# A change to a kernel

A Trainium2 kernel in raw Bass. Each change is traced through the code before it is run; then its result is given, and at the end why.

## The inputs

The reference program's inputs, by name, type and shape:

~~~text
x: float32 [128, 32, 256]
ctx_1024: float32 [128, 257, 256]
L0_xattn_Wq: float32 [256, 256]
L0_xattn_bq: float32 [256]
L0_xattn_Wk: float32 [256, 256]
L0_xattn_bk: float32 [256]
L0_xattn_Wv: float32 [256, 256]
L0_xattn_bv: float32 [256]
L0_xattn_Wo: float32 [256, 256]
L0_xattn_bo: float32 [256]
L0_attn_w_Q: float32 [256, 256]
L0_attn_w_K: float32 [256, 256]
L0_attn_w_V: float32 [256, 256]
L0_ffn_router_w: float32 [8, 256]
L0_ffn_w_gate: float32 [8, 512, 256]
L0_ffn_w_up: float32 [8, 512, 256]
L0_ffn_w_down: float32 [8, 256, 512]
L1_xattn_Wq: float32 [256, 256]
L1_xattn_Wo: float32 [256, 256]
L1_attn_W_qkv: float32 [256, 3072]
L1_attn_W_out: float32 [1024, 256]
L1_ffn_weight: float32 [256, 256]
~~~

## The kernel

This version passes the check below. Parts that the changes do not touch are left out, as marked.

~~~python
from contextlib import ExitStack
import numpy as np
import concourse.bass as bass
from concourse import mybir
F32 = mybir.dt.float32
F32R = mybir.dt.float32r
BF16 = mybir.dt.bfloat16
U32 = mybir.dt.uint32
I32 = mybir.dt.int32
ALU = mybir.AluOpType
ACT = mybir.ActivationFunctionType
AX_X = mybir.AxisListType.X
P = 128
B, T, D = 128, 32, 256
S = 257
S_EVEN = S + 1
KD = D // P
H = 16
BPG = P // T
G = B * T // P
GPS = 4
SB = -(-S // 32)
SP = SB * 32
SG = G // GPS
# ... lines 25 to 28 left out
E, HID = 8, 512
KH = HID // P
W_GATE = KD * HID
W_EXPERT = 2 * W_GATE + KH * D
# ... lines 33 to 36 left out
READY = B - 25
D1 = 64
F1 = H * D1
QK, W_TILES = 2 * F1 // P, 3
LAST = G - GPS
BIT_UNITS = [range(g, g + GPS) for g in range(0, LAST, GPS)] + [range(g, g + 1) for g in range(LAST, G)]
# ... lines 43 to 56 left out
    def at(self, *event):
        assert self.events[self.raised] == event, (self.name, self.events[self.raised], event)
        self.raised += 1
        return self.sem, self.by
class Engine:
    def __init__(self, do):
        self.do, self.seen = do, {}
    def wait_ge(self, count, *event):
        value = count.value[event]
        if self.seen.get(count.name, 0) < value:
            self.do.wait_ge(count.sem, value)
            self.seen[count.name] = value
# ... lines 69 to 74 left out
        before, self.emptied[slot] = self.emptied[slot], (count, *event)
# ... lines 76 to 82 left out
        self.stats, self.aggr = (count(f"{name}_{n}", grid(tags, range(SG), range(GPS))) for n in ("stats", "aggr"))
        self.var, self.rstd, self.xn = (count(f"{name}_{n}", grid(tags, range(SG))) for n in ("var", "rstd", "xn"))
        self.mean, self.shift = (count(f"{name}_{n}", grid(on_act, range(SG))) for n in ("mean", "shift"))
        self.T = count(f"{name}_T", grid(tags, range(SG), range(KD)))
class Signals:
    def __init__(self, nc, stack):
# ... lines 89 to 128 left out
        self.s_v = count("s_v", grid(("s1",), g, half))
        self.s_score, self.s_max, self.s_shift, self.s_exp, self.s_probT, self.s_inv, self.s_pv, self.s_out = (
            count("s_" + n, grid(SELF, g)) for n in ("score", "max", "shift", "exp", "probT", "inv", "pv", "out"))
# ... lines 132 to 152 left out
        blocks = range(SG * QK)
        self.r_qkv_ps = count("r_qkv_ps", [event for n in range(1 - GPS, G) for event in [
            *[("qk", m) for m in range((n + GPS - 1) * GPS, (n + GPS) * GPS) if m in blocks], *[("v", n, c) for c in half if n >= 0]]])
        self.r_w, self.r_rot = count("r_w", grid(blocks)), count("r_rot", grid(blocks))
        self.r_moved = [count(f"r_moved{i}", grid(blocks[i::W_TILES], range(2)), 16) for i in range(W_TILES)]
        self.s_masked = count("s_masked", grid(g))
        self.a_hi, self.a_lo = (count("a_" + n, grid(g, (1, 0))) for n in ("hi", "lo"))
        self.a_o_ps, self.s_x1 = count("a_o_ps", grid(g)), count("s_x1", grid(g))
        self.bit_w_in, self.bit_w, self.bit_sum = count("bit_w_in", [()], 16), count("bit_w", grid(range(6))), count("bit_sum", [()])
        self.bit_stats, self.bit_aggr, self.bit_T, self.bit_zT, self.bit_y_ps, self.bit_x = (
            count("bit_" + n, grid(g)) for n in ("stats", "aggr", "T", "zT", "y_ps", "x"))
# ... lines 164 to 168 left out
        self.stored = count("stored", grid(units), 16)
# ... lines 170 to 178 left out
def split_product(pe, out, lhs, rhs, pieces):
    steps = []
# ... lines 181 to 183 left out
    for n, (a, b) in enumerate(steps):
        last = pe.do.matmul(out, a, b, start=n == 0, stop=n == len(steps) - 1)
# ... lines 186 to 191 left out
class Weight(Split):
# ... lines 193 to 197 left out
        self.columns = int(np.prod(shape[1:])) // len(stages)
    def load(self, sp):
        for i, stage in enumerate(self.stages):
            sp.do.dma_start(stage[:, 0:self.columns], self.dram[:, i * self.columns:(i + 1) * self.columns]).then_inc(
                *self.s.w_in[self.tag, self.name].at(i))
    def split_hi(self, act, *some):
        for i, stage in enumerate(self.stages):
# ... lines 205 to 208 left out
            act.do.activation(self.hi[:, c], stage[:, 0:self.columns], ACT.Copy).then_inc(*self.s.w_hi.at(self.tag, self.name, i))
    def split_lo(self, dve, *some):
        for i, stage in enumerate(self.stages):
# ... lines 212 to 216 left out
            dve.do.tensor_tensor(self.lo[:, c], stage[:, 0:self.columns], self.hi[:, c].bitcast(F32), ALU.subtract).then_inc(
                *self.s.w_lo.at(self.tag, self.name, i))
    def await_split(self, pe):
        last = len(self.stages) - 1
        pe.wait_ge(self.s.w_hi, self.tag, self.name, last)
        pe.wait_ge(self.s.w_lo, self.tag, self.name, last)
    def part(self, k, c0, c1):
        return self.pair(lambda t: t[:, k * self.width + c0:k * self.width + c1])
class LayerNorm:
    def __init__(self, nc, stack, s, tag, X, consts, dest, buffers=1, on_act=False, tiles=None, held=1):
        self.s, self.tag, self.X, self.consts, self.dest, self.held = s, tag, X, consts, dest, held
        self.c, self.on_act = s.norms[tag], on_act
        t = tiles or (lambda n, shape: stack.enter_context(nc.sbuf_tensor(f"ln_{n}_{tag}", shape, F32)))
        self.stats = t("stats", [P, GPS, 6])
# ... lines 231 to 235 left out
        self.xn = [t(f"xn{i}", [P, GPS, D]) for i in range(buffers)]
    def rows(self, i):
        return self.xn[i % len(self.xn)][:, :, :]
    def own(self, i):
        return slice(i % self.held * GPS, (i % self.held + 1) * GPS)
    def take_stats(self, dve, i, j):
        c, tag, own = self.c, self.tag, self.own(i)
        dve.do.bn_stats(self.stats[:, j, :], self.X[:, GPS * i + j, :]).then_inc(*c.stats.at(tag, i, j))
        dve.wait_ge(c.stats, tag, i, j)
        dve.do.bn_aggr(self.mv[:, own.start + j, :], self.stats[:, j, :]).then_inc(*c.aggr.at(tag, i, j))
        if j == GPS - 1:
            dve.wait_ge(c.aggr, tag, i, j)
            if self.on_act and i >= self.held:
                dve.wait_ge(c.xn if self.held > 1 else c.shift, tag, i - self.held)
            dve.do.tensor_scalar(self.var[:, own], self.mv[:, own, 1], LN_EPS, None, ALU.add).then_inc(*c.var.at(tag, i))
            if self.on_act:
                dve.do.tensor_scalar(self.minus_mean[:, own], self.mv[:, own, 0], -1.0, None, ALU.mult).then_inc(*c.mean.at(tag, i))
    def root(self, pool, i):
        c, tag, own = self.c, self.tag, self.own(i)
        pool.wait_ge(c.var, tag, i)
        if self.on_act and i >= self.held:
            pool.wait_ge(c.xn, tag, i - self.held)
        pool.do.tensor_tensor(self.rstd[:, own], self.var[:, own], self.consts["minus_half"][:, :], ALU.pow).then_inc(*c.rstd.at(tag, i))
        if self.on_act:
            pool.wait_ge(c.rstd, tag, i)
            pool.wait_ge(c.mean, tag, i)
            pool.do.tensor_tensor(self.shift[:, own], self.minus_mean[:, own], self.rstd[:, own], ALU.mult).then_inc(*c.shift.at(tag, i))
    def scale(self, dve, i):
        c, tag, first = self.c, self.tag, self.own(i).start
        dve.wait_ge(c.rstd, tag, i)
        if i >= len(self.xn):
            dve.wait_ge(c.T, tag, i - len(self.xn), KD - 1)
# ... lines 268 to 271 left out
        ins.then_inc(*c.xn.at(tag, i))
    def scale_on_act(self, act, i, some=range(GPS)):
        c, tag, first = self.c, self.tag, self.own(i).start
        act.wait_ge(c.shift, tag, i)
        if i >= len(self.xn):
            act.wait_ge(c.T, tag, i - len(self.xn), KD - 1)
        for j in some:
            n = first + j
            ins = act.do.activation(self.rows(i)[:, j, :], self.X[:, GPS * i + j, :], ACT.Identity, bias=self.shift[:, n:n + 1],
                                    scale=self.rstd[:, n:n + 1])
        if some[-1] == GPS - 1:
            ins.then_inc(*c.xn.at(tag, i))
    def turn_to(self, pe, i, k, bank, emptied):
        pe.wait_ge(self.c.xn, self.tag, i)
# ... lines 286 to 290 left out
    def turn(self, pe, i, k, ring):
        bank, emptied = ring.take(("xT", i, k), self.s.xT_lo, self.tag, i, k)
        self.turn_to(pe, i, k, bank, emptied)
    def at(self, t, i, k):
        return t[:, k, :] if t.shape[2] == GPS * P else t[:, k, i * GPS * P:(i + 1) * GPS * P]
# ... lines 296 to 308 left out
class Gates:
# ... lines 310 to 336 left out
        at = (KD * e + k % KD) * HID
# ... lines 338 to 341 left out
    def fetch(self, sp, w, e):
        sp.wait_ge(self.s.gate_left, N_SPLIT - 1, "lo")
        begin, down, end = e * W_EXPERT, e * W_EXPERT + 2 * W_GATE, (e + 1) * W_EXPERT
        sp.do.dma_start(w[:, begin:down], self.lo_out[:, 2 * e * W_GATE:2 * (e + 1) * W_GATE]).then_inc(*self.s.e_in.at(e, "lo"))
        sp.do.dma_start(w[:, down:end], self.experts[e][:, 2 * W_GATE:]).then_inc(*self.s.e_in.at(e, "others"))
# ... lines 347 to 349 left out
class Ready:
    END = 229344
    def __init__(self, nc, s, X, consts, mats):
# ... lines 353 to 358 left out
        def part(at, size, k):
# ... lines 360 to 371 left out
    def turn(self, pe, k, banks):
        bank, emptied = banks.take(("ready", k), self.s.t_xT, 0, k)
        self.ln.turn_to(pe, 0, k, bank, emptied)
    def keep_turned(self, act, k, banks):
        act.wait_ge(self.ln.c.T, "s0", 0, k)
        act.do.activation(self.xT[:, k, :], banks["ready", k][:, :], ACT.Copy).then_inc(*self.s.t_xT.at(0, k))
# ... lines 378 to 386 left out
        for begin, end in ((0, self.EARLY * KD * S), (2 * ctx + y + 6 * wide, 2 * ctx + y + 6 * wide + KD * D)):
# ... lines 388 to 412 left out
class CrossAttention:
    def __init__(self, nc, stack, s, tag, X, ctx, consts, mats, biases, first, share=None, y_out=None, x_left=None, gates=None, opening=None, ready=None):
        self.s, self.tag, self.X, self.ctx, self.consts, self.biases, self.first = s, tag, X, ctx, consts, biases, first
# ... lines 416 to 451 left out
        self.banks = Ring([stack.enter_context(nc.psum_tensor(f"ps_{i}_{tag}", [P, 512], F32)) for i in range(3)])
# ... lines 453 to 550 left out
    def tensor(self, pe):
        s, tag, w, banks = self.s, self.tag, self.w, self.banks
# ... lines 553 to 570 left out
        def project_v(b, j):
            bank, emptied = banks.take(("v", b, j), s.v, tag, b, j)
            pe.wait_ge(s.ctx_hi, tag, b)
            pe.wait_ge(s.ctx_lo, tag, b)
            pe.wait_ge(s.pad, tag)
            w["v"].await_split(pe)
            if emptied:
                pe.wait_ge(*emptied)
            split_product(pe, bank[:, 0:S_EVEN], lambda k: w["v"].part(k, j * P, (j + 1) * P),
                          lambda k: self.ctxT[b % 3].pair(lambda t: t[:, k, 0:S_EVEN]), KD).then_inc(*s.v_ps.at(b, j))
        def scores(b):
# ... lines 582 to 608 left out
        def project_out(a):
# ... lines 610 to 661 left out
        s, tag, banks = self.s, self.tag, self.banks
# ... lines 663 to 753 left out
    def vector(self, dve):
        s, tag, banks = self.s, self.tag, self.banks
        def find_max(b, half):
# ... lines 757 to 760 left out
            dve.do.tensor_reduce(self.neg_max[b % 2][:, r], self.ps[:, r, 0:S], AX_X, ALU.max, negate=True).then_inc(
# ... lines 762 to 804 left out
        def add_out(g):
            dve.wait_ge(s.o_ps, tag, g // 2)
            dve.do.tensor_tensor(self.X[:, g, :], self.X[:, g, :], banks["o", g][:, 0:D], ALU.add).then_inc(*s.x_out.at(tag, g))
# ... lines 808 to 851 left out
        for i in range(B + self.lag + 4):
# ... lines 853 to 900 left out
            if self.ready and 0 <= i - READY < (SG - 1) * GPS:
                group, of = divmod(i - READY, GPS)
# ... lines 903 to 975 left out
class SelfSoftmax:
# ... lines 977 to 982 left out
    def scores(self, pe, g, q_k):
        s, R = self.s, self.order.R
        if g:
            pe.wait_ge(s.s_masked, g - 1)
        for heads, q, k in q_k(g):
            for b in range(BPG):
                for r in range(R):
                    ins = pe.do.matmul(self.score[b * T:(b + 1) * T, r, heads, :], q(b, r), k(b, r), start=True, stop=True)
        ins.then_inc(*s.s_score.at("s1", g))
    def mask(self, dve, g):
        s, t, e = self.s, self.t, g % 2
        shifted = t["shifted"][0][:, :]
        dve.wait_ge(s.s_score, "s1", g)
        if g:
            dve.wait_ge(s.s_exp, "s1", g - 1)
        for r in range(self.order.R):
            ins = dve.do.scalar_tensor_tensor(out=self.cell(shifted)[:, r], in0=self.score[:, r], scalar=self.scale,
                                              in1=self.bound.unsqueeze(1).to_broadcast([P, self.order.NH, T]), op0=ALU.mult, op1=ALU.min)
        ins.then_inc(*s.s_masked.at(g))
# ... lines 1002 to 1018 stand in the diff
        dve.wait_ge(s.s_exp, "s1", g)
        dve.do.reciprocal(t["inv"][e][:, :], t["sums"][e][:, :]).then_inc(*s.s_inv.at("s1", g))
        dve.wait_ge(s.s_inv, "s1", g)
        dve.do.tensor_tensor(by_head(t["prob"][0][:, :]), by_head(t["prob"][0][:, :]),
                             t["inv"][e][:, :].unsqueeze(2).to_broadcast([P, H, T]), ALU.mult).then_inc(*s.s_even.at(g))
        dve.wait_ge(s.s_even, g)
        if g >= 2:
            dve.wait_ge(s.s_pv, "s1", g - 2)
        dve.do.transpose(t["probT"][e][:, :], t["prob"][0][:, :]).then_inc(*s.s_probT.at("s1", g))
    def weigh(self, pe, g, out, v, dv):
        s, probT = self.s, self.t["probT"][g % 2]
        pe.wait_ge(s.s_probT, "s1", g)
        for n in range(H // 2):
# ... lines 1032 to 1038 left out
        ins.then_inc(*s.s_pv.at("s1", g))
# ... lines 1040 to 1047 left out
        self.end = nc.sbuf_base + E * W_EXPERT * 4
        self.tile = stack.enter_context(nc.sbuf_tensor("w_moe", [P, E * W_EXPERT], F32))
    def place(self, name, shape):
        at, self.free = self.free, self.free + -(-int(np.prod(shape[1:])) * 4 // 32) * 32
        assert self.free <= self.end
        return self.nc.alloc_sbuf_tensor_at(name, shape, F32, offset=at)
class SelfAttention0:
    def __init__(self, nc, stack, s, X, consts, ready, w):
        self.s, self.X, self.consts = s, X, consts
# ... lines 1057 to 1068 left out
        self.add = [sb(f"add{i}", [P, D]) for i in range(2)]
# ... lines 1070 to 1084 left out
    def turn(self, pe, i, k, banks):
        bank, emptied = banks.take(("xT", i, k), self.s.t_xT, i, k)
        self.ln.turn_to(pe, i, k, bank, emptied)
    def keep_turned(self, act, i, k, banks):
        act.wait_ge(self.ln.c.T, "s0", i, k)
        if i >= 2:
            act.wait_ge(self.s.t_ps["v"], "s0", i - 2, KD - 1)
        act.do.activation(self.xT[i % 2][:, k, :], banks["xT", i, k][:, :], ACT.Copy).then_inc(*self.s.t_xT.at(i, k))
# ... lines 1093 to 1123 left out
    def scores(self, pe, g):
# ... lines 1125 to 1138 left out
    def find_max(self, dve, g):
# ... lines 1140 to 1142 left out
        dve.do.tensor_reduce(self.neg_max[e][:, :, :], src, AX_X, ALU.max, negate=True).then_inc(*s.s_max.at("s0", g))
        if g >= 2:
            dve.wait_ge(s.s_exp, "s0", g - 2)
# ... lines 1146 to 1148 left out
    def exponent(self, act, g):
        s, e = self.s, g % 2
        act.wait_ge(s.s_shift, "s0", g)
        if g >= 2:
            act.wait_ge(s.s_probT, "s0", g - 2)
        act.do.activation(self.prob[e][:, :, :, :], self.shifted[e][:, :, :, :], ACT.Exp).then_inc(*s.s_exp.at("s0", g))
    def turn_prob(self, dve, g):
        s, e = self.s, g % 2
        flat = lambda t: t[:, :, :, :].rearrange("p r b k -> p (r b k)")
        dve.wait_ge(s.s_exp, "s0", g)
# ... lines 1159 to 1161 left out
    def weigh(self, pe, g):
# ... lines 1163 to 1173 left out
    def normalise(self, dve, g):
# ... lines 1175 to 1180 left out
        dve.do.tensor_tensor(self.add[e][:, :].rearrange("p (h d) -> p h d", d=XD), src[:, :, 0:XD],
                             self.inv[e][:, :].unsqueeze(2).to_broadcast([P, H, XD]), ALU.mult).then_inc(*s.s_out.at("s0", g))
    def add_out(self, pool, g):
        pool.wait_ge(self.s.s_out, "s0", g)
        pool.do.tensor_tensor(self.X[:, g, :], self.X[:, g, :], self.add[g % 2][:, :], ALU.add).then_inc(*self.s.s_x0.at(g))
class Router:
    def __init__(self, nc, stack, s, X, consts, mats, kept, xn_out, x_left):
        self.s, self.X, self.consts, self.mats, self.kept, self.xn_out, self.x_left = s, X, consts, mats, kept, xn_out, x_left
# ... lines 1189 to 1196 left out
        self.top, self.which, self.which_f = sb("top", [P, GPS, 8]), sb("which", [P, GPS, 8], U32), sb("which_f", [P, GPS, 2])
# ... lines 1198 to 1200 left out
    def leave_rows(self, sp, i):
        g = slice(i * GPS, (i + 1) * GPS)
        sp.wait_ge(self.s.s_x0, i * GPS + GPS - 1)
        sp.wait_ge(self.ln.c.xn, "moe", i)
# ... lines 1205 to 1207 left out
    def scale(self, act, i):
        if i >= 2:
            act.wait_ge(self.s.xn_left[i % 2], i - 2, "xn")
        self.ln.scale_on_act(act, i)
    def turn(self, pe, i, k, banks):
        bank, emptied = banks.take(("rows", i, k), self.s.m_xT, i, k)
        self.ln.turn_to(pe, i, k, bank, emptied)
    def keep_turned(self, act, i, k, banks):
        act.wait_ge(self.ln.c.T, "moe", i, k)
        if i >= 2:
            act.wait_ge(self.s.logit_ps, i - 2)
        act.do.activation(self.xT[i % 2][:, k, :], banks["rows", i, k][:, :], ACT.Copy).then_inc(*self.s.m_xT.at(i, k))
# ... lines 1220 to 1232 left out
    def exponent(self, act, i):
        act.wait_ge(self.s.route, i, 2)
        act.do.activation(self.prob[:, :, :], self.logit[:, :, :], ACT.Exp).then_inc(*self.s.route_exp.at(i))
    def shift(self, dve, i, banks):
# ... lines 1237 to 1241 left out
        dve.do.tensor_reduce(self.stat[:, 0, :], logit, AX_X, ALU.max, negate=True).then_inc(*s.route.at(i, 1))
# ... lines 1243 to 1245 left out
    def choose(self, dve, i):
# ... lines 1247 to 1250 left out
        dve.do.tensor_reduce(self.stat[:, 1, :], self.prob[:, :, :], AX_X, ALU.add).then_inc(*s.route.at(i, 3))
# ... lines 1252 to 1263 left out
        dve.do.tensor_tensor(self.stat[:, 2, :], self.top[:, :, 0], self.top[:, :, 1], ALU.add).then_inc(*s.route.at(i, 8))
# ... lines 1265 to 1314 left out
class SelfAndRouter:
# ... lines 1316 to 1319 left out
        self.banks = Ring([stack.enter_context(nc.psum_tensor(f"ps_{i}_s0", [P, 512], F32)) for i in range(2)])
        assert nc.sbuf_base <= ready.limit
    def steps(self):
        for g in range(G + 2 * GPS - 1):
            i, j = g // GPS, g % GPS
            now = g if g < G else None
            after = i + 1 if i + 1 < SG else None
            rows = i - 1 if 0 <= i - 1 < SG else None
            routed = i - 2 if 0 <= i - 2 < SG else None
            yield g, now, j, after, rows, routed
    def sync(self, sp):
# ... lines 1331 to 1333 left out
        for g, now, j, after, rows, routed in self.steps():
# ... lines 1335 to 1348 left out
        for i in range(2):
            sp.wait_ge(self.s.xn_left[i], SG - 2 + i, "xn")
    def tensor(self, pe):
        a, router, banks = self.self, self.router, self.banks
# ... lines 1353 to 1355 left out
        for g, now, j, after, rows, routed in self.steps():
# ... lines 1357 to 1380 left out
        a, router, banks = self.self, self.router, self.banks
# ... lines 1382 to 1386 left out
        for g, now, j, after, rows, routed in self.steps():
# ... lines 1388 to 1407 left out
        a, router, banks = self.self, self.router, self.banks
# ... lines 1409 to 1415 left out
        for g, now, j, after, rows, routed in self.steps():
# ... lines 1417 to 1451 left out
        for g, now, j, after, rows, routed in self.steps():
# ... lines 1453 to 1458 left out
class Experts:
# ... lines 1460 to 1490 left out
        self.banks = Ring([ps(str(i)) for i in range(4)])
# ... lines 1492 to 1494 left out
    def tensor(self, pe):
        s, banks = self.s, self.banks
# ... lines 1497 to 1560 left out
        for t in range(N_TILES + 1):
            before = base
# ... lines 1563 to 1574 left out
        s, banks = self.s, self.banks
# ... lines 1576 to 1602 left out
    def vector(self, dve):
        s, banks = self.s, self.banks
        def prefix(shift, n, *name):
            now, moved = slice(E, 2 * E), slice(E - shift, 2 * E - shift)
            dve.do.tensor_tensor(self.ends[1 - n][:, now], self.ends[n][:, now], self.ends[n][:, moved], ALU.add).then_inc(
                *s.plan.at(*name))
            dve.wait_ge(s.plan, *name)
        def plan():
# ... lines 1611 to 1628 left out
            dve.do.tensor_reduce(self.slot[:, :], self.at_own[:, :, :, :].rearrange("p n g e -> p (n g) e"), AX_X, ALU.add).then_inc(
# ... lines 1630 to 1638 left out
        def plan_experts():
# ... lines 1640 to 1643 left out
            dve.do.tensor_reduce(self.owner[:, :], self.passed[:, :, :], AX_X, ALU.add).then_inc(*s.plan.at("owner"))
# ... lines 1645 to 1662 left out
        def decode():
# ... lines 1664 to 1672 left out
            dve.wait_ge(s.plan, "second")
# ... lines 1674 to 1708 left out
    def gpsimd(self, pool):
        s = self.s
        def fetch(t):
            pool.wait_ge(s.plan, "from_token")
            for i in range(2):
                pool.wait_ge(s.xn_left[i], SG - 2 + i, "xn")
# ... lines 1715 to 1733 left out
class BitLinear:
    def __init__(self, nc, stack, s, X, consts, weight, banks, out):
        self.s, self.X, self.consts, self.weight, self.banks, self.out = s, X, consts, weight, banks, out
# ... lines 1737 to 1742 left out
        self.stats, self.mv = sb("stats", [P, G, 6]), sb("mv", [P, G, 2])
        self.var, self.rstd, self.minus_mean, self.shift, self.top, self.inv, self.back = (
            sb(n, [P, G]) for n in ("var", "rstd", "minus_mean", "shift", "top", "inv", "back"))
        self.xn = [sb(f"xn{i}", [P, GPS, D]) for i in range(2)]
        self.zT = [sb(f"zT{i}", [P, D], BF16) for i in range(3)]
# ... lines 1748 to 1763 stand in the diff
        if emptied:
            pe.wait_ge(*emptied)
        pe.do.matmul(bank[:, 0:1], self.consts["ones"][:, :], self.row[:, :], start=True, stop=True).then_inc(*self.s.bit_sum.at())
    def sum_rows(self, dve):
        dve.wait_ge(self.s.bit_w_in)
        dve.do.tensor_reduce(self.row[:, :], self.w32[:, :], AX_X, ALU.add, apply_absolute_value=True).then_inc(*self.s.bit_w.at(0))
# ... lines 1770 to 1782 left out
    def take_stats(self, dve, g):
        s = self.s
        dve.wait_ge(s.s_x1, g)
        dve.do.bn_stats(self.stats[:, g, :], self.X[:, g, :]).then_inc(*s.bit_stats.at(g))
        dve.wait_ge(s.bit_stats, g)
        dve.do.bn_aggr(self.mv[:, g, :], self.stats[:, g, :]).then_inc(*s.bit_aggr.at(g))
        u = self.unit(g)
        if g == BIT_UNITS[u][-1]:
            sg = self.columns(u)
            dve.wait_ge(s.bit_aggr, g)
            dve.do.tensor_scalar(self.minus_mean[:, sg], self.mv[:, sg, 0], -1.0, None, ALU.mult)
            dve.do.tensor_scalar(self.var[:, sg], self.mv[:, sg, 1], LN_EPS, None, ALU.add).then_inc(*s.bit_var.at(u))
    def root(self, pool, u):
        sg = self.columns(u)
        pool.wait_ge(self.s.bit_var, u)
        pool.do.tensor_tensor(self.rstd[:, sg], self.var[:, sg], self.consts["minus_half"][:, 0:len(BIT_UNITS[u])], ALU.pow).then_inc(
            *self.s.bit_rstd.at(u, "rstd"))
        pool.wait_ge(self.s.bit_rstd, u, "rstd")
# ... lines 1801 to 1824 stand in the diff
        ins.then_inc(*s.bit_z0.at(u))
    def round_z(self, dve, u):
        s, xn = self.s, self.rows(u)
        dve.wait_ge(s.bit_z0, u)
        dve.do.tensor_scalar(xn, xn, 127.0, -128.0, ALU.min, ALU.max).then_inc(*s.bit_z1.at(u))
        dve.wait_ge(s.bit_z1, u)
        dve.do.tensor_scalar(xn, xn, ROUND, ROUND, ALU.add, ALU.subtract).then_inc(*s.bit_z.at(u))
    def turn(self, pe, g):
        bank, emptied = self.banks.take(("z", g), self.s.bit_zT, g)
        pe.wait_ge(self.s.bit_z, self.unit(g))
        if emptied:
            pe.wait_ge(*emptied)
        for k in range(KD):
            ins = pe.do.transpose(bank[:, k * P:(k + 1) * P], self.xn[g // GPS % 2][:, g % GPS, k * P:(k + 1) * P],
                                  self.consts["ident"][:, :])
        ins.then_inc(*self.s.bit_T.at(g))
    def keep_turned(self, act, g):
        act.wait_ge(self.s.bit_T, g)
        if g >= 3:
            act.wait_ge(self.s.bit_y_ps, g - 3)
        act.do.activation(self.zT[g % 3][:, :], self.banks["z", g][:, 0:D], ACT.Copy).then_inc(*self.s.bit_zT.at(g))
    def product(self, pe, g):
        bank, emptied = self.banks.take(("bit_y", g), self.s.bit_x, g)
        pe.wait_ge(self.s.bit_zT, g)
        pe.wait_ge(self.s.bit_w, 5)
        if emptied:
            pe.wait_ge(*emptied)
        for k in range(KD):
            ins = pe.do.matmul(bank[:, 0:D], self.zT[g % 3][:, k * P:(k + 1) * P], self.wq[:, k * D:(k + 1) * D],
                               start=k == 0, stop=k == KD - 1)
        ins.then_inc(*self.s.bit_y_ps.at(g))
    def add(self, dve, g):
        dve.wait_ge(self.s.bit_y_ps, g)
        dve.wait_ge(self.s.bit_back, self.unit(g))
        dve.do.scalar_tensor_tensor(out=self.X[:, g, :], in0=self.banks["bit_y", g][:, 0:D], scalar=self.back[:, g:g + 1],
                                    in1=self.X[:, g, :], op0=ALU.mult, op1=ALU.add).then_inc(*self.s.bit_x.at(g))
class SelfAttention1:
    def __init__(self, nc, stack, s, X, consts, mats, out, opening):
        self.s, self.X, self.consts = s, X, consts
# ... lines 1864 to 1870 left out
        self.NB = F1 // 512
# ... lines 1872 to 1878 left out
        self.banks = Ring([stack.enter_context(nc.psum_tensor(f"ps_{i}_{tag}", [P, 512], F32)) for i in range(4)])
        self.out = halves[:, :, 256:512].rearrange("p b (n q) -> p b n q", q=T)
        self.soft = SelfSoftmax(s, order, self.t, halves[:, 0:R, 0:order.NH * T].rearrange("p r (n q) -> p r n q", q=T),
                                D1 ** -0.5, consts["causal"][:, :])
        self.bit = BitLinear(nc, stack, s, X, consts, mats["bit"], self.banks, out)
        flat = lambda a: a[:, :, :].rearrange("p a b -> p (a b)")
        self.wqkv = [opening.wq, *opening.wkv]
        for i in (1, 2):
            self.wqkv[i].hi, self.wqkv[i].lo = [stack.enter_context(nc.sbuf_tensor(f"w_qkv{i}_s1_{part}", [P, KD * F1], F32R))
                                                for part in ("hi", "lo")]
        self.wout = Weight(nc, stack, s, tag, "out", mats["out"], [flat(a) for a in self.bit.xn])
    def out_part(self, c):
        return self.out[:, 2 * c:2 * c + 2, :, :]
    def attn_part(self, t, c):
        return t[:, :].rearrange("p (n b q) -> p b n q", n=H // 2, q=T)[:, 2 * c:2 * c + 2, :, :]
    def cell(self, m):
        n, part, a = m // QK, m % QK // GPS, m % GPS
        return self.cells[:, a * GPS:(a + 1) * GPS, part, :] if n % 2 else self.cells[:, a * GPS + part, :, :]
    def cell_of(self, g, m):
        n, of, part, a = g // GPS, g % GPS, m // GPS, m % GPS
        return self.cells[:, a * GPS + of, part, :] if n % 2 else self.cells[:, a * GPS + part, of, :]
# ... lines 1900 to 1924 stand in the diff
                if m >= W_TILES:
# ... lines 1926 to 1934 stand in the diff
        def project(m):
            n, i, c = m // QK, m % QK // (QK // 2), m % (QK // 2)
            bank, emptied = banks.take(("qk", m), s.r_w, m)
            self.ln.await_turned(pe, n)
# ... lines 1939 to 1941 left out
            split_product(pe, bank[:, :], lambda k: self.wqkv[i].part(k, c * P, (c + 1) * P),
                          lambda k: self.xT[n % 2].pair(lambda a: a[:, k, :]), KD).then_inc(*s.r_qkv_ps.at("qk", m))
        def project_v(g, c):
            n, j = g // GPS, g % GPS
            bank, emptied = banks.take(("v", g, c), s.s_v, tag, g, c)
            self.ln.await_turned(pe, n)
            if emptied:
                pe.wait_ge(*emptied)
            self.wqkv[2].await_split(pe)
            split_product(pe, bank[:, :], lambda k: self.xT[n % 2].pair(lambda a: a[:, k, j * P:(j + 1) * P]),
                          lambda k: self.wqkv[2].part(k, c * 512, (c + 1) * 512), KD).then_inc(*s.r_qkv_ps.at("v", g, c))
        def q_k(g):
            at = lambda m: (lambda b, r: self.cell_of(g, m)[r * D1:(r + 1) * D1, b * T:(b + 1) * T])
            return [(n, at(n), at(QK // 2 + n)) for n in range(self.soft.order.NH)]
        def project_out(g):
            bank, emptied = banks.take(("o", g), s.s_x1, g)
            pe.wait_ge(s.a_hi, g, 0)
            pe.wait_ge(s.a_lo, g, 0)
            if emptied:
                pe.wait_ge(*emptied)
# ... lines 1962 to 1968 stand in the diff
                pe.wait_ge(s.r_rot, (g - 1) // GPS * QK + QK - 1)
                if g >= 3:
                    pe.wait_ge(s.a_lo, g - 3, 0)
# ... lines 1972 to 1999 stand in the diff
            for k in range(KD):
                if i >= 2:
                    act.wait_ge(s.r_qkv_ps, "v", (i - 1) * GPS - 1, self.NB - 1)
                self.ln.keep_hi(act, i, k, banks, self.xT[i % 2])
        def keep_v(g, c):
            act.wait_ge(s.r_qkv_ps, "v", g, c)
            if g >= 2:
                act.wait_ge(s.s_pv, tag, g - 2)
            act.do.activation(self.v[g % 2][:, c * 512:(c + 1) * 512], banks["v", g, c][:, :], ACT.Copy).then_inc(
                *s.s_v.at(tag, g, c))
        def attn_hi(g, c):
            act.wait_ge(s.s_pv, tag, g)
            if g:
                act.wait_ge(s.a_o_ps, g - 1)
# ... lines 2014 to 2047 stand in the diff
            for k in range(KD):
                if i >= 2:
                    dve.wait_ge(s.r_qkv_ps, "v", (i - 1) * GPS - 1, self.NB - 1)
                self.ln.keep_lo(dve, i, k, banks, self.xT[i % 2])
        def rotate(m):
            by_batch = lambda a: a.rearrange("p (n q) -> p n q", q=T)
            n, part, bank = m // QK, m % QK // GPS, banks["qk", m]
            dve.wait_ge(s.r_qkv_ps, "qk", m)
            if n:
                dve.wait_ge(s.s_score, tag, (n - 1) * GPS + part)
            cos = self.consts["cos"].unsqueeze(1).unsqueeze(1).to_broadcast([P, GPS, BPG, T])
            dve.do.tensor_tensor(self.cell(m).rearrange("p g (b q) -> p g b q", q=T),
                                 bank[:, :].rearrange("p (g b q) -> p g b q", g=GPS, q=T), cos, ALU.mult)
            if m >= W_TILES:
# ... lines 2062 to 2067 stand in the diff
                dve.wait_ge(s.a_o_ps, g - 1)
            dve.wait_ge(s.a_hi, g, c)
# ... lines 2070 to 2088 stand in the diff
                attn_lo(g - 2, 1)
                attn_lo(g - 2, 0)
            if before:
                self.soft.divide(dve, g - 1)
# ... lines 2093 to 2119 stand in the diff
            e, cell = m % W_TILES, self.cell(m)
# ... lines 2121 to 2134 stand in the diff
            return stack.enter_context(nc.sbuf_tensor(name, shape, F32))
        s = Signals(nc, stack)
        X = sb("X", [P, G, D])
        table = sb("constants", list(a["tables"].shape))
        starts = np.cumsum([0, *TABLES.values()])
# ... lines 2140 to 2143 left out
        pe, dve, act, pool, sp = Engine(nc.tensor), Engine(nc.vector), Engine(nc.scalar), Engine(nc.gpsimd), Engine(nc.sync)
# ... lines 2145 to 2198 left out
    rows = np.arange(P)
# ... lines 2200 to 2220 left out
def lay_out(i):
    def pieces(m):
        return m.reshape(m.shape[0] // P, P, m.shape[1]).transpose(1, 0, 2)
    def columns(head, d):
        return (head * XD + d).reshape(-1)
# ... lines 2226 to 2260 left out
    rows = r.results[0]["out"].transpose(1, 0, 2).reshape(B, T, D)
    return rows[np.argsort(BATCHES)]
~~~

## The check

Each version is built for the chip and then run in the instruction-level simulator with its race detector on. The run must end, and the outputs must be finite and agree with the reference within bounds. A version can fail by a data race, a semaphore race, a deadlock, NaN or inf, wrong values, a read of memory that it has not written, or a refusal by the build. The simulator fills memory that was never written with NaN and refuses most reads of bytes that still belong to an earlier tile.

## Change 1, to the kernel above

~~~diff
--- before.py
+++ after.py
@@ -1002,17 +1002,18 @@
         dve.wait_ge(s.s_masked, g)
         dve.do.tensor_reduce(self.stat(t["neg_max"][e][:, :]), self.cell(shifted), AX_X, ALU.max, negate=True).then_inc(
             *s.s_max.at("s1", g))
-    def exponent(self, act, g):
+    def exponent(self, act, g, heads=range(H)):
         s, t, e = self.s, self.t, g % 2
         act.wait_ge(s.s_max, "s1", g)
         if g:
             act.wait_ge(s.s_probT, "s1", g - 1)
             act.wait_ge(s.s_inv, "s1", g - 1)
-        for n in range(H):
+        for n in heads:
             own = slice(n * T, (n + 1) * T)
             ins = act.do.activation(t["prob"][0][:, own], t["shifted"][0][:, own], ACT.Exp, bias=t["neg_max"][e][:, n:n + 1],
                                     accum_out=t["sums"][e][:, n:n + 1])
-        ins.then_inc(*s.s_exp.at("s1", g))
+        if heads[-1] == H - 1:
+            ins.then_inc(*s.s_exp.at("s1", g))
     def divide(self, dve, g):
         s, t, e = self.s, self.t, g % 2
         by_head = lambda a: a.rearrange("p (h q) -> p h q", q=T)
@@ -1748,16 +1749,15 @@
     def load(self, sp):
         sp.do.dma_start(self.w32[:, :], self.weight.rearrange("p a b -> p (a b)")).then_inc(*self.s.bit_w_in.at())
     def store(self, sp, u):
-        rows = slice(BIT_UNITS[u][0], BIT_UNITS[u][-1] + 1)
         sp.wait_ge(self.s.bit_x, BIT_UNITS[u][-1])
-        sp.do.dma_start(self.out[:, rows, :], self.X[:, rows, :]).then_inc(*self.s.stored.at(u))
+        sp.do.dma_start(self.out[:, self.columns(u), :], self.X[:, self.columns(u), :]).then_inc(*self.s.stored.at(u))
     def unit(self, g):
-        return [u for u, groups in enumerate(BIT_UNITS) if g in groups][0]
+        return min(g // GPS, LAST // GPS) + max(g - LAST, 0)
     def columns(self, u):
         return slice(BIT_UNITS[u][0], BIT_UNITS[u][-1] + 1)
     def rows(self, u):
-        of = [g % GPS for g in BIT_UNITS[u]]
-        return self.xn[BIT_UNITS[u][0] // GPS % 2][:, of[0]:of[-1] + 1, :]
+        first, last = BIT_UNITS[u][0], BIT_UNITS[u][-1]
+        return self.xn[first // GPS % 2][:, first % GPS:last % GPS + 1, :]
     def sum_weight(self, pe):
         bank, emptied = self.banks.take("bit_w", self.s.bit_w, 1)
         pe.wait_ge(self.s.bit_w, 0)
@@ -1801,24 +1801,26 @@
         pool.do.tensor_tensor(self.shift[:, sg], self.minus_mean[:, sg], self.rstd[:, sg], ALU.mult).then_inc(
             *self.s.bit_rstd.at(u, "shift"))
     def scale_on_act(self, act, u):
-        s, xn, i = self.s, self.rows(u), BIT_UNITS[u][0] // GPS
+        s, xn = self.s, self.rows(u)
         act.wait_ge(s.bit_rstd, u, "shift")
-        if i >= 2:
-            act.wait_ge(s.bit_T, (i - 1) * GPS - 1)
+        if BIT_UNITS[u][-1] >= 2 * GPS:
+            act.wait_ge(s.bit_T, BIT_UNITS[u][-1] - 2 * GPS)
         for j, g in enumerate(BIT_UNITS[u]):
             ins = act.do.activation(xn[:, j, :], self.X[:, g, :], ACT.Identity, bias=self.shift[:, g:g + 1],
                                     scale=self.rstd[:, g:g + 1])
         ins.then_inc(*s.bit_xn.at(u))
-    def quantise(self, dve, u):
-        s, sg, xn = self.s, self.columns(u), self.rows(u)
+    def find_top(self, dve, u):
+        s, sg = self.s, self.columns(u)
         dve.wait_ge(s.bit_xn, u)
-        dve.do.tensor_reduce(self.top[:, sg], xn, AX_X, ALU.max, apply_absolute_value=True).then_inc(*s.bit_top.at(u))
+        dve.do.tensor_reduce(self.top[:, sg], self.rows(u), AX_X, ALU.max, apply_absolute_value=True).then_inc(*s.bit_top.at(u))
         dve.wait_ge(s.bit_top, u)
         dve.do.tensor_scalar(self.top[:, sg], self.top[:, sg], 1e-8, None, ALU.add).then_inc(*s.bit_a.at(u))
         dve.wait_ge(s.bit_a, u)
         dve.do.reciprocal(self.inv[:, sg], self.top[:, sg]).then_inc(*s.bit_inv.at(u))
         dve.do.tensor_scalar(self.back[:, sg], self.top[:, sg], self.wscale[:, 0:1], 1.0 / 127.0, ALU.mult, ALU.mult).then_inc(
             *s.bit_back.at(u))
+    def multiply(self, dve, u):
+        s, xn = self.s, self.rows(u)
         dve.wait_ge(s.bit_inv, u)
         for j, g in enumerate(BIT_UNITS[u]):
             ins = dve.do.tensor_scalar(xn[:, j, :], xn[:, j, :], self.inv[:, g:g + 1], 127.0, ALU.mult, ALU.mult)
@@ -1900,25 +1902,18 @@
     def blocks(self, g):
         return [m for m in range((g + GPS - 1) * GPS, (g + GPS) * GPS) if m < SG * QK]
     def steps(self):
-        for g in range(1 - GPS, G + GPS):
+        for g in range(1 - GPS, LAST + 1):
             n, part = divmod(g + GPS - 1, GPS)
-            yield g, 0 <= g < G, 1 <= g <= G, 2 <= g < G + 2, n + 1, part
-    def bits(self, g):
-        m = g - GPS - 5
-        if m < LAST - GPS:
-            return [], [m] if m >= 0 else []
-        return [([LAST - 4, LAST - 3], [LAST - 2, LAST - 1]), ([], [LAST, LAST + 1, LAST + 2]), ([], [LAST + 3])][m - LAST + GPS]
-    def stats(self, g):
-        return [g - 3] if 0 <= g - 3 < LAST else [], [g - 2] if LAST <= g - 2 < G else []
-    def scaled(self, g):
-        return [u for u, groups in enumerate(BIT_UNITS) if g == groups[-1] + (4 if groups[-1] <= LAST else 3)]
-    def rounded(self, g):
-        return [u for u, groups in enumerate(BIT_UNITS) if g == groups[-1] + (5 if groups[-1] < LAST else 4 if groups[-1] == LAST else 3)]
+            yield g, g >= 0, g >= 1, g >= 2, n + 1, part, g - GPS - 5
+    def end(self):
+        return range(LAST + 1, G + 1)
+    def ends_at(self, g):
+        return [u for u, groups in enumerate(BIT_UNITS) if groups[-1] == g]
     def sync(self, sp):
         s = self.s
         self.wout.load(sp)
         self.bit.load(sp)
-        for g, now, before, out, n, part in self.steps():
+        for g, now, before, out, n, part, last in self.steps():
             for m in self.blocks(g):
                 e = m % W_TILES
                 sp.wait_ge(s.r_w, m)
@@ -1926,9 +1921,10 @@
                     sp.wait_ge(s.r_rot, m - W_TILES)
                 for x in range(2):
                     sp.do.dma_start(self.moved[e][x::2, :], self.w_tiles[e][1 - x::2, :]).then_inc(*s.r_moved[e].at(m, x))
-            for m in sum(self.bits(g), []):
-                if m == BIT_UNITS[self.bit.unit(m)][-1]:
-                    self.bit.store(sp, self.bit.unit(m))
+            for u in self.ends_at(last):
+                self.bit.store(sp, u)
+        for u in range(self.bit.unit(LAST - GPS - 1), len(BIT_UNITS)):
+            self.bit.store(sp, u)
         sp.wait_ge(s.stored, len(BIT_UNITS) - 1)
     def tensor(self, pe):
         s, tag, banks = self.s, self.tag, self.banks
@@ -1962,7 +1958,12 @@
             self.wout.await_split(pe)
             split_product(pe, bank[:, 0:D], lambda k: self.attnT.pair(lambda a: a[:, k * P:(k + 1) * P]),
                           lambda k: self.wout.part(k, 0, D), F1 // P).then_inc(*s.a_o_ps.at(g))
-        for g, now, before, out, n, part in self.steps():
+        def weigh(g):
+            pe.wait_ge(s.s_v, tag, g, self.NB - 1)
+            if g + 1 < G:
+                pe.wait_ge(s.s_masked, g + 1)
+            self.soft.weigh(pe, g, self.out, self.v[g % 2], D1)
+        for g, now, before, out, n, part, last in self.steps():
             if g == 2:
                 self.bit.sum_weight(pe)
             if before:
@@ -1972,28 +1973,56 @@
                 self.soft.scores(pe, g - 1, q_k)
             for m in self.blocks(g):
                 project(m)
-            first, second = self.bits(g)
-            for m in first:
-                self.bit.turn(pe, m)
-            for m in first:
-                self.bit.product(pe, m)
             if out:
-                pe.wait_ge(s.s_v, tag, g - 2, self.NB - 1)
-                if before:
-                    pe.wait_ge(s.s_masked, g - 1)
-                self.soft.weigh(pe, g - 2, self.out, self.v[g % 2], D1)
+                weigh(g - 2)
             if now:
                 project_v(g, 0)
                 project_v(g, 1)
             if n < SG and part == 3:
                 for k in range(KD):
                     self.ln.turn(pe, n, k, banks)
-            for m in second:
-                self.bit.turn(pe, m)
+            if last >= 0:
+                self.bit.turn(pe, last)
             if out:
                 project_out(g - 2)
-            for m in second:
-                self.bit.product(pe, m)
+            if last >= 0:
+                self.bit.product(pe, last)
+        bit = self.bit
+        for g in self.end():
+            if g == G:
+                bit.turn(pe, LAST - GPS - 1)
+            pe.wait_ge(s.a_lo, g - 3, 0)
+            self.soft.scores(pe, g - 1, q_k)
+            if g < G:
+                project_v(g, 0)
+            if g == G:
+                bit.product(pe, LAST - GPS - 1)
+            weigh(g - 2)
+            if g < G:
+                project_v(g, 1)
+            if g < G:
+                bit.turn(pe, g - GPS - 5)
+                project_out(g - 2)
+                bit.product(pe, g - GPS - 5)
+        bit.turn(pe, LAST - 4)
+        bit.turn(pe, LAST - 3)
+        project_out(G - 2)
+        bit.product(pe, LAST - 4)
+        bit.product(pe, LAST - 3)
+        weigh(G - 1)
+        bit.turn(pe, LAST - 2)
+        bit.turn(pe, LAST - 1)
+        project_out(G - 1)
+        bit.product(pe, LAST - 2)
+        bit.product(pe, LAST - 1)
+        bit.turn(pe, LAST)
+        bit.turn(pe, LAST + 1)
+        bit.product(pe, LAST)
+        bit.product(pe, LAST + 1)
+        bit.turn(pe, LAST + 2)
+        bit.product(pe, LAST + 2)
+        bit.turn(pe, LAST + 3)
+        bit.product(pe, LAST + 3)
     def scalar(self, act):
         s, tag, banks = self.s, self.tag, self.banks
         def prepare(i):
@@ -2014,34 +2043,55 @@
             act.do.activation(self.attn_part(self.attnT.hi, c), self.out_part(c), ACT.Copy).then_inc(*s.a_hi.at(g, c))
         for w in self.wqkv[1:]:
             w.split_hi(act)
-        for g, now, before, out, n, part in self.steps():
-            first, second = self.bits(g)
-            last_rows = [u for u in self.scaled(g) if g > G + 1]
-            for u in self.scaled(g):
-                if u not in last_rows:
-                    self.bit.scale_on_act(act, u)
+        for g, now, before, out, n, part, last in self.steps():
+            for u in self.ends_at(g - 4):
+                self.bit.scale_on_act(act, u)
             if g == 1:
                 self.wout.split_hi(act)
-            if before and self.blocks(g):
+            if before:
                 self.soft.exponent(act, g - 1)
-            for m in first:
-                self.bit.keep_turned(act, m)
             if out:
                 attn_hi(g - 2, 1)
                 attn_hi(g - 2, 0)
-            if before and not self.blocks(g):
-                self.soft.exponent(act, g - 1)
             if now:
                 keep_v(g, 0)
                 keep_v(g, 1)
             if n < SG and part == 3:
                 prepare(n)
-            for m in second:
-                self.bit.keep_turned(act, m)
-            for u in last_rows:
-                self.bit.scale_on_act(act, u)
+            if last >= 0:
+                self.bit.keep_turned(act, last)
             if n < SG and part == 2:
                 self.ln.scale_on_act(act, n)
+        bit = self.bit
+        for g in self.end():
+            if g == G:
+                bit.keep_turned(act, LAST - GPS - 1)
+            self.soft.exponent(act, g - 1, range(H // 2))
+            attn_hi(g - 2, 1)
+            attn_hi(g - 2, 0)
+            self.soft.exponent(act, g - 1, range(H // 2, H))
+            if g < G:
+                keep_v(g, 0)
+                keep_v(g, 1)
+            if g < G:
+                bit.keep_turned(act, g - GPS - 5)
+            if g == LAST + 2:
+                bit.scale_on_act(act, bit.unit(LAST - 1))
+            if g == LAST + 3:
+                bit.scale_on_act(act, bit.unit(LAST))
+        bit.keep_turned(act, LAST - 4)
+        bit.keep_turned(act, LAST - 3)
+        bit.scale_on_act(act, bit.unit(LAST + 1))
+        attn_hi(G - 1, 1)
+        attn_hi(G - 1, 0)
+        bit.scale_on_act(act, bit.unit(LAST + 2))
+        bit.keep_turned(act, LAST - 2)
+        bit.keep_turned(act, LAST - 1)
+        bit.keep_turned(act, LAST)
+        bit.keep_turned(act, LAST + 1)
+        bit.scale_on_act(act, bit.unit(LAST + 3))
+        bit.keep_turned(act, LAST + 2)
+        bit.keep_turned(act, LAST + 3)
     def vector(self, dve):
         s, tag, banks = self.s, self.tag, self.banks
         def prepare(i):
@@ -2062,6 +2112,9 @@
                 dve.wait_ge(s.r_moved[m % W_TILES], m - W_TILES, 1)
             sin = self.consts["sin"].unsqueeze(1).to_broadcast([P, GPS * BPG, T])
             dve.do.tensor_tensor(by_batch(self.w_tiles[m % W_TILES][:, :]), by_batch(bank[:, :]), sin, ALU.mult).then_inc(*s.r_w.at(m))
+        def add_out(g):
+            dve.wait_ge(s.a_o_ps, g)
+            dve.do.tensor_tensor(self.X[:, g, :], self.X[:, g, :], banks["o", g][:, 0:D], ALU.add).then_inc(*s.s_x1.at(g))
         def attn_lo(g, c):
             dve.wait_ge(s.s_pv, tag, g)
             if g:
@@ -2070,19 +2123,16 @@
             dve.do.tensor_tensor(self.attn_part(self.attnT.lo, c), self.out_part(c), self.attn_part(self.attnT.hi, c).bitcast(F32),
                                  ALU.subtract).then_inc(*s.a_lo.at(g, c))
         self.wqkv[1].split_lo(dve)
-        for g, now, before, out, n, part in self.steps():
+        for g, now, before, out, n, part, last in self.steps():
             if g == 1:
                 self.wout.split_lo(dve)
                 self.bit.sum_rows(dve)
             if g == 2:
                 self.bit.quantise_weight(dve)
-            first, second = self.bits(g)
             if before:
                 self.soft.mask(dve, g - 1)
             for m in self.blocks(g):
                 rotate(m)
-            for m in first:
-                self.bit.add(dve, m)
             if g == -1:
                 self.wqkv[2].split_lo(dve)
             if out:
@@ -2093,27 +2143,63 @@
             if n < SG and part < 2:
                 for i in (2 * part, 2 * part + 1):
                     self.ln.take_stats(dve, n, i)
-            if g > G + 1:
-                for m in second:
-                    self.bit.add(dve, m)
-            for u in self.scaled(g):
-                self.bit.quantise(dve, u)
-            for u in self.rounded(g):
+            for u in self.ends_at(g - 4):
+                self.bit.find_top(dve, u)
+                self.bit.multiply(dve, u)
+            for u in self.ends_at(g - 5):
                 self.bit.round_z(dve, u)
             if n < SG and part == 3:
                 prepare(n)
-            before_sum, behind_sum = self.stats(g)
-            for m in before_sum:
-                self.bit.take_stats(dve, m)
+            if g >= 3:
+                self.bit.take_stats(dve, g - 3)
             if out:
-                dve.wait_ge(s.a_o_ps, g - 2)
-                dve.do.tensor_tensor(self.X[:, g - 2, :], self.X[:, g - 2, :], banks["o", g - 2][:, 0:D], ALU.add).then_inc(
-                    *s.s_x1.at(g - 2))
-            for m in behind_sum:
-                self.bit.take_stats(dve, m)
-            if g <= G + 1:
-                for m in second:
-                    self.bit.add(dve, m)
+                add_out(g - 2)
+            if last >= 0:
+                self.bit.add(dve, last)
+        bit = self.bit
+        for g in self.end():
+            self.soft.mask(dve, g - 1)
+            if g == LAST + 3:
+                bit.find_top(dve, bit.unit(LAST - 1))
+            if g == G:
+                bit.round_z(dve, bit.unit(LAST - 1))
+            attn_lo(g - 2, 1)
+            attn_lo(g - 2, 0)
+            if g == LAST + 3:
+                bit.multiply(dve, bit.unit(LAST - 1))
+            if g == G:
+                bit.add(dve, LAST - GPS - 1)
+                bit.find_top(dve, bit.unit(LAST))
+                bit.multiply(dve, bit.unit(LAST))
+                bit.round_z(dve, bit.unit(LAST))
+            self.soft.divide(dve, g - 1)
+            if g == LAST + 1:
+                bit.take_stats(dve, g - 3)
+            add_out(g - 2)
+            bit.take_stats(dve, g - 2)
+            if g < G:
+                bit.add(dve, g - GPS - 5)
+        bit.add(dve, LAST - 4)
+        bit.add(dve, LAST - 3)
+        attn_lo(G - 1, 1)
+        attn_lo(G - 1, 0)
+        bit.find_top(dve, bit.unit(LAST + 1))
+        bit.multiply(dve, bit.unit(LAST + 1))
+        bit.round_z(dve, bit.unit(LAST + 1))
+        add_out(G - 1)
+        bit.take_stats(dve, G - 1)
+        bit.find_top(dve, bit.unit(LAST + 2))
+        bit.multiply(dve, bit.unit(LAST + 2))
+        bit.round_z(dve, bit.unit(LAST + 2))
+        bit.add(dve, LAST - 2)
+        bit.add(dve, LAST - 1)
+        bit.add(dve, LAST)
+        bit.add(dve, LAST + 1)
+        bit.find_top(dve, bit.unit(LAST + 3))
+        bit.multiply(dve, bit.unit(LAST + 3))
+        bit.round_z(dve, bit.unit(LAST + 3))
+        bit.add(dve, LAST + 2)
+        bit.add(dve, LAST + 3)
     def gpsimd(self, pool):
         s = self.s
         def rotate(m):
@@ -2121,14 +2207,15 @@
             pool.wait_ge(s.r_w, m)
             pool.wait_ge(s.r_moved[e], m, 1)
             pool.do.tensor_tensor(cell, cell, self.moved[e][:, :].rearrange("p (g q) -> p g q", g=GPS), ALU.add).then_inc(*s.r_rot.at(m))
-        for g, now, before, out, n, part in self.steps():
+        for g, now, before, out, n, part, last in self.steps():
             for m in self.blocks(g):
                 rotate(m)
             if n < SG and part == 1:
                 self.ln.root(pool, n)
-            for m in sum(self.stats(g), []):
-                if m == BIT_UNITS[self.bit.unit(m)][-1]:
-                    self.bit.root(pool, self.bit.unit(m))
+            for u in self.ends_at(g - 3):
+                self.bit.root(pool, u)
+        for u in range(self.bit.unit(LAST - 1), len(BIT_UNITS)):
+            self.bit.root(pool, u)
 def build(nc, a, out):
     with ExitStack() as stack:
         def sb(name, shape):
~~~

### Trace

1. Hunks in order.
- `exponent` gets `heads`; `s_exp` is raised only when `heads[-1] == H - 1`. Touches `prob`, `sums`.
- `store`, `unit`, `rows` are rewritten.
- `scale_on_act` waits for `bit_T` of `BIT_UNITS[u][-1] - 2 * GPS`; `quantise` becomes `find_top` and `multiply`.
- `steps` ends at `LAST` and yields `last = g - GPS - 5`; `end()` and `ends_at` replace `bits`, `stats`, `scaled`, `rounded`.
- SP stores by unit, with a tail.
- PE gets a `weigh` helper, a tail over `end()` and straight-line code.
- ACT and DVE get matching tails; `add_out` is a helper; Pool gets a tail of `root` calls.

2. Constants. G = 128 * 32 / 128 = 32, GPS = 4, SG = 8, QK = 16, LAST = 28, NB = 2. `BIT_UNITS` has units 0 to 6 of four groups and 7 to 10 for groups 28, 29, 30, 31. `unit(27)` = 6 + 0, `unit(28)` = 7 + 0, `unit(31)` = 7 + 3 = 10. `rows(10)` is `xn[7 % 2][:, 3:4, :]`. The indexing matches.

3. `exponent`. Does a half call raise twice? `range(8)` ends at 7, so nothing is raised; `range(8, 16)` ends at 15, so `s_exp` is raised once per group. The half order with `attn_hi` between changes no buffer, and the waits for `s_max`, `s_probT` and `s_inv` precede the first half. Closed.

4. `xn` reuse. Unit 6 (groups 24 to 27) overwrites what held 16 to 19; the wait is `bit_T` 19. Unit 7 overwrites row 0 of the tile that held 20 to 23; the wait is `bit_T` 20. Unit 10 waits for 23. Middle unit 4 waits for 11. Each wait names the last old row overwritten. Closed.

5. Event order. Main steps run g = -3 to 28, so `last` reaches 19. `end()` is 29 to 32: turns 20, 21, 22 at g = 29, 30, 31, then `LAST - GPS - 1` = 23 at g = 32, then 24 to 31. Products, `keep_turned` and `add` follow the same sequence. `project_v` runs for 29 to 31 in the order of `r_qkv_ps`. Blocks at g = 28 are `range(124, 128)`, the last ones. On DVE, `take_stats(25)` is at g = 28, 26 and 27 at g = 29, then 28, 29, 30, and 31 at the end. Nothing is skipped.

6. PE scores. In the main loop the lines are `pe.wait_ge(s.r_rot, (g - 1) // GPS * QK + QK - 1)`, then `a_lo`, then `self.soft.scores(pe, g - 1, q_k)`. At g = 28 the argument is 27 // 4 * 16 + 15 = 111. In the tail the lines are `pe.wait_ge(s.a_lo, g - 3, 0)` and `self.soft.scores(pe, g - 1, q_k)`. At g = 29 the old loop waited for 28 // 4 * 16 + 15 = 127. The tail has no `r_rot` wait. Does `scores(28)` need it?

7. What `scores(28)` reads. `cell_of(28, m)`: n = 7, of = 0, odd layout, `cells[:, a * GPS + 0, part, :]` for m = 0 to 15, because `q_k` uses `at(n)` and `at(QK // 2 + n)` with n over `NH` heads-pairs. m = 15 is `cells[:, 12, 3, :]`. Block 127 is n = 7, part = 15 // 4 = 3, a = 3, and `cell(127)` is `cells[:, 12:16, 3, :]`, which holds those bytes. The last writer is Pool: `pool.do.tensor_tensor(cell, cell, self.moved[e]..., ALU.add).then_inc(*s.r_rot.at(m))`, issued at step g = 28 for m = 124 to 127.

8. Is Pool's write ordered through something else before PE reads? PE's waits between `scores(27)` and `scores(28)`:
- `weigh(26)`: `s_v` 26, `s_masked` 27, `s_probT` 26, raised by ACT and DVE.
- Bank releases for qk, v, z, o, y: `r_w`, `s_v`, `bit_zT`, `s_x1`, `bit_x`, also ACT and DVE.
- `project_out(26)`: `a_hi`, `a_lo` of 26. `turn(19)`: `bit_z` of unit 4, old.
- In the tail, `a_lo` 26 again and `s_masked` 27 inside `scores`.
DVE reaches `attn_lo(26)` after its own `rotate(127)`, so its cosine product may be ordered. That rotation waits for `r_moved` 124 only, which says SP's DMA for 124 landed, not that Pool added 127. SP waits for `r_rot` 124 before moving block 127, but what it then raises is `r_moved` for 127, which Pool alone consumes. Pool's next signals after `r_rot` 127 are the `bit_rstd` of unit 6, used by ACT at g = 30, later than `scores(28)`. Among printed lines no chain leads from Pool's add for 125 to 127 to the PE read.

9. Could timing save it? `rotate(124)` on DVE waits for `s_score` 27, so the last blocks rotate while PE does the projections, `weigh(26)` and `project_v(28)`. Pool may well finish first, so values may be right, but nothing orders it. The Trainium skill's overview page says the engines run in parallel and synchronise only through semaphores, and that unsynchronised access to one memory is a hazard. A detector that works on ordering reports read against write in `cells`.

10. Banks in the tail, for an earlier deadlock. Ring of 4; PE takes v28_0, v28_1, z19, o26, y19, then v29_0 (frees v28_1, ACT step 28), v29_1 (z19), z20 (o26, DVE step 28), o27 (y19), y20 (v29_0). At g = 32: z23 needs v31_1, y23 needs z22, z24 needs o29, z25 needs y22; all are released before their consumers need anything later. z24 needs `bit_z` of unit 6, rounded by DVE at g = 32 after `mask(31)`, whose score precedes it on PE. No cycle is seen, and step 29 is reached.

11. Other tail waits. `weigh(g)` waits for `s_masked` g + 1 when g + 1 < G: at g = 29 that is 28, issued after `scores(28)`, while DVE's `mask(28)` needs `s_score` 28 and `s_exp` 27. Sound. SP stores start at `unit(23)` = 5, after units 0 to 4 were stored in the loop (`last` = 19). Pool's tail starts at `unit(27)` = 6, and unit 5 ran at g = 26. These close.

12. Weighing. The tail's first `scores(28)` reads blocks 125 to 127 of `cells` with no order against Pool's in-place add, since the wait for `r_rot` 127 went away with the old loop. It is structural, independent of schedule. Later `scores` calls lack it too. Wrong values are only possible and would come with the same access. The forecast is a data race.

Verdict before the run: it fails with a data race (chance of passing: 4 in 100).

### Result

The version failed with a data race.

~~~text
RaceCondition: Single-core race (core 0)
READ(cells_s1) without proper synchronization with prior op WRITE(cells_s1) which is Pool instruction #749, but this READ is only synchronized with Pool instructions through #748.
Prior Instruction I-51755 :  PL TensorTensor wait:S[r_moved2]>=1312 out=[dt.float32@cells_s1_set+4352:[[8192, 128], [512, 4], [1, 128]]] in=[dt.float32@cells_s1_set+4352:[[8192, 128], [512, 4], [1, 128]], dt.float32@moved2_s1_set:[[512, 128], [1, 512]]] op=AluOpType.add  update:S[r_rot]++1
Current Instruction I-49957 :  PE Matmult out=[dt.float32@ps_halves_s1_set+64:[[2048, 32], [1, 32]]] in=[dt.float32@cells_s1_set+4352:[[8192, 64], [1, 32]], dt.float32@cells_s1_set+4096:[[8192, 64], [1, 32]]] start_tensor_calc=True stop_tensor_calc=True tile_size=(64, 32) tile_position=(0, 0) 
~~~

## Trying a fix

Steps 6 to 8 found it. Pool #749 waits for `r_moved2` 1312 = 41 * 32: block 122, +4352. The read is `scores(28)`, m = 10. Order reaches only block 121, through SP's `r_rot` wait before moving 124, so 122 to 127 lack order. The tail needs `r_rot` 127.

~~~diff
--- before.py
+++ after.py
@@ -1992,4 +1992,5 @@
             if g == G:
                 bit.turn(pe, LAST - GPS - 1)
+            pe.wait_ge(s.r_rot, (g - 1) // GPS * QK + QK - 1)
             pe.wait_ge(s.a_lo, g - 3, 0)
             self.soft.scores(pe, g - 1, q_k)
~~~

At g = 29 to 31, and at 32, the wait resolves to `r_rot` 127, Pool's last add, so every tail read of `cells` follows all writes. PE has already issued projection 127; DVE, SP and Pool need nothing later from PE to finish that block, so no cycle arises. No count changes. The tail's bank order, `bit_T` waits and store order were traced without a gap; the remaining risk is a second fault hidden in left-out lines. Chance of passing: 91 in 100.

The patched version passed the check.

The pass confirms that the restored wait removes the reported race, that the check finds no second fault behind it and that the tail ends without a deadlock; the patched version was not run on a chip. The patch cures the fault. `scores(28)` reads blocks 112 to 127, so 127 is the count it needs. For g = 30 to 32 `Engine.wait_ge` finds the value in `seen` and issues nothing. The peeled tail stays whole.

## Why change 1 failed

A semaphore wait orders PE behind Pool only as far as the count it names. The old loop put `pe.wait_ge(s.r_rot, (g - 1) // GPS * QK + QK - 1)` before every `scores` call, and at g = 29 that named the last block. The new tail kept only the `a_lo` wait before `scores(28)`, and no other wait of PE leads back to Pool's adds for blocks 122 to 127. A chip has the hazard too, since the Trainium skill's overview page says engines run in parallel and synchronise only through semaphores. Whether a chip would give wrong values was not tried.

The trace in hindsight. The forecast was right. Steps 6 to 8 decided it, through the missing `r_rot` wait for 127.

Step 8 is true but too narrow where it says no chain leads "from Pool's add for 125 to 127": the unordered blocks are 122 to 127. Its account of `r_moved` 124 missed that SP waits for `r_rot` 121 before that move, so PE's knowledge ends at 121. Step 12 is too narrow for the same reason, with "reads blocks 125 to 127".

The result bears out step 9: the detector reported a read against a write in `cells`. It also shows that no deadlock stops the run before `scores(28)`, and the patched version's pass bears out steps 10 and 11.

To carry over. When the last trips of a loop are peeled into a separate tail, list every cross-engine wait that preceded each call in the loop body and check that each tail trip still has it, or is ordered by another chain, up to the count that its own reads need. Here that count is `r_rot` of the last block before `scores(28)`.
